# A change to a kernel

A Trainium2 kernel in raw Bass. Each change is traced through the code before it is run; then its result is given, and at the end why.

## The inputs

The reference program's inputs, by name, type and shape:

~~~text
x: float32 [2, 256, 512]
ctx_4096: float32 [2, 512, 512]
L0_xattn_x1_scale: float32 [1]
L0_xattn_x1_zp: float32 [1]
L0_xattn_x2_scale: float32 [1]
L0_xattn_x2_zp: float32 [1]
L0_ffn_c1_w: float32 [16, 512]
L0_ffn_c2_w: float32 [1792, 16]
L0_ffn_w1: float32 [1792, 512]
L0_ffn_w2t: float32 [1792, 512]
L1_xattn_Wq: float32 [512, 4096]
L1_xattn_bq: float32 [4096]
L1_xattn_Wkv: float32 [512, 2048]
L1_xattn_bkv: float32 [2048]
L1_xattn_Wo: float32 [4096, 512]
L1_xattn_bo: float32 [512]
L1_ffn_route_w: float32 [8, 512]
L1_ffn_A: float32 [8, 16, 512]
L1_ffn_Bw: float32 [8, 512, 16]
~~~

## The kernel

This version passes the check below. Parts that the changes do not touch are left out, as marked.

~~~python
from contextlib import ExitStack
import concourse.bass as bass
from concourse import mybir
ALU = mybir.AluOpType
ACT = mybir.ActivationFunctionType
AX_X = mybir.AxisListType.X
F32 = mybir.dt.float32
F32R = mybir.dt.float32r
BF16 = mybir.dt.bfloat16
P = 128
BATCH, SEQ, DIM, CTX = 2, 256, 512, 512
TOK = BATCH * SEQ
TT = TOK // P
KD = DIM // P
MT = CTX // P
INTER, BLK, RANK = 1792, 32, 16
CHUNK = 256
NCHUNK = INTER // CHUNK
CI = CHUNK // P
NHEAD, NKV, HDIM = 32, 8, 128
G = NHEAD // NKV
EXP, ER = 8, 128
EPS = 1e-5
QMAX = 255.0
CENTRE = 128.0
ROUND = 1.5 * 2.0 ** 23
SCALE = 1.0 / HDIM ** 0.5
RING = 5
UNITS = 16
SETUP = (("ctx", 0, 0), ("ctx", 0, 1), ("xq", 0), ("ctx", 0, 2), ("xq", 1), ("col", 0), ("ctx", 0, 3), ("xq", 2), ("xq", 3),
         ("c2", 0), ("col", 1), ("c1",), ("c2", 1), ("c2", 2), ("c2", 3), ("bias",), ("ctx", 1, 0), ("ctx", 1, 1),
         ("ctx", 1, 2), ("ctx", 1, 3))
SETUP_BANKS = 4
C2_PIECES = -(-INTER // 512)
def xattn_ffn_kernel(nc: bass.Bass, x_in, ctx_in, s1_in, z1_in, s2_in, z2_in, c1_in, c2_in, w1_in, w2_in,
                     wq_in, bq_in, wkv_in, bkv_in, wo_in, bo_in, route_in, a_in, bw_in, out):
    with ExitStack() as ctx:
        def sbuf(stack, name, shape, dt):
            return stack.enter_context(nc.sbuf_tensor(name, shape, dt))
        def pair(stack, name, shape):
            return (sbuf(stack, name + "_hi", shape, F32R), sbuf(stack, name + "_lo", shape, F32R))
        def sem(name):
            return ctx.enter_context(nc.semaphore(name))
        x = sbuf(ctx, "x", [P, TT, DIM], F32)
        ctxT = pair(ctx, "ctxT", [P, KD, BATCH * CTX])
        xT = pair(ctx, "xT", [P, KD, TOK])
        bo_row = sbuf(ctx, "bo_row", [P, DIM], F32)
        ident = sbuf(ctx, "ident", [P, P], F32)
        ident_b = sbuf(ctx, "ident_b", [P, P], BF16)
        ones_b = sbuf(ctx, "ones_b", [P, P], BF16)
        bias_all = sbuf(ctx, "bias_all", [P, 48], F32)
        bias_q = sbuf(ctx, "bias_q", [P, G], F32)
        bias_k = sbuf(ctx, "bias_k", [P, 1], F32)
        bias_v = sbuf(ctx, "bias_v", [P, 1], F32)
        stats = sbuf(ctx, "stats", [P, TT, 6], F32)
# ... lines 56 to 133 left out
        bank = [ctx.enter_context(nc.psum_tensor(f"bank{i}", [P, 512], F32)) for i in range(8)]
        ld_scal, ld_c1, ld_c2, ld_bias, ld_bo = (sem(f"ld_{n}") for n in ("scal", "c1", "c2", "bias", "bo"))
        ld_x = [sem(f"ld_x{b}") for b in range(BATCH)]
        ld_ctx = [sem(f"ld_ctx{b}") for b in range(BATCH)]
# ... lines 138 to 141 left out
        dve_step = sem("dve_step")
        setup_made, setup_read = sem("setup_made"), sem("setup_read")
        c1T_lo, c2_spread, c2_made = sem("c1T_lo"), sem("c2_spread"), sem("c2_made")
        scales_ready, ctx_scaled, ctx_clipped, x_quant = (
            sem(n) for n in ("scales_ready", "ctx_scaled", "ctx_clipped", "x_quant"))
        ctx_quant = [sem(f"ctx_quant{b}") for b in range(BATCH)]
        row_summed, ab_made, ctxT_lo = sem("row_summed"), sem("ab_made"), sem("ctxT_lo")
        var_made, sqrt_made, xn_made = sem("var_made"), sem("sqrt_made"), sem("xn_made")
        xT_made, xT_hi, xT_lo = sem("xT_made"), sem("xT_hi"), sem("xT_lo")
        t_made, t_hi, t_lo = sem("t_made"), sem("t_hi"), sem("t_lo")
        raT_made, raT_read, bT_made, bT_read = sem("raT_made"), sem("raT_read"), sem("bT_made"), sem("bT_read")
# ... lines 153 to 158 left out
        oh_turned, oh_read = sem("oh_turned"), sem("oh_read")
        y_made = sem("y_made")
        w_hi, w_lo = sem("w_hi"), sem("w_lo")
        proj_made, proj_hi, proj_read = sem("proj_made"), sem("proj_hi"), sem("proj_read")
# ... lines 163 to 170 left out
        x_rows = x_in.rearrange("b (t p) d -> p (b t) d", p=P)
        out_rows = out.rearrange("b (t p) d -> p (b t) d", p=P)
        ctx_rows = ctx_in.rearrange("b (t p) d -> b p t d", p=P)
        w1_rows = w1_in.rearrange("(c i p) d -> c p i d", i=CI, p=P)
        w2_rows = w2_in.rearrange("(c i p) d -> c p i d", i=CI, p=P)
        wq_cols = wq_in.rearrange("(k p) n -> k p n", p=P)
        wkv_cols = wkv_in.rearrange("(k p) n -> p k n", p=P)
        wo_rows = wo_in.rearrange("(g j p) d -> g j p d", j=G, p=P)
        def s_bank(u):
            return bank[(0, 1, 6, 7)[u % 4]][:, :]
        def o_bank(quad):
            return bank[4 + quad % 2][:, :]
        def set_bank(idx):
            return bank[(0, 1, 6, 7, 2, 3, 6, 7, 6, 7)[idx]][:, :]
        def early_bank(b):
            return bank[5 + b][:, :]
        def out_bank(t, last):
            return bank[((0, 1, 6, 7) if last else (6, 7, 5, 5))[t]][:, :]
        def setup_count(*job):
            return SETUP.index(job) + 1
        def x_bank(n, kk):
            return bank[((0, 3, 5, 6), (2, 3, 4, 5))[n][kk]][:, :]
        def flat(tile):
            return tile[:, :, :].rearrange("p a b -> p (a b)")
        def c2_piece(i):
            at, n = 512 * i, min(512, INTER - 512 * i)
            return c2_stack[:, at:at + n], ctx_work[:, i, 0:n]
        def hidden(b):
            return bank[4 + b][:, 0:2 * (ER + EXP)].rearrange("p (t n) -> p t n", t=2)
        def mm3(dst, left, right, start, stop, sl=None, sr=None):
            nc.tensor.matmul(dst, left(0), right(0), start=start, stop=False)
            nc.tensor.matmul(dst, left(0), right(1), start=False, stop=False)
            return nc.tensor.matmul(dst, left(1), right(0), start=False, stop=stop)
        block = ctx.enter_context(nc.Block())
        @block.sync
        def _(sp):
            for b in range(BATCH):
                sp.dma_start(x[:, 2 * b:2 * b + 2, :], x_rows[:, 2 * b:2 * b + 2, :]).then_inc(ld_x[b], 16)
            for i, src in enumerate((s1_in, s2_in, z1_in, z2_in)):
                sp.dma_start(scal[:, i:i + 1], src.rearrange("(a n) -> a n", a=1).to_broadcast([P, 1])).then_inc(ld_scal, 16)
            for b in range(BATCH):
                sp.dma_start(ctx_raw[:, b * MT:(b + 1) * MT, :], ctx_rows[b]).then_inc(ld_ctx[b], 16)
            sp.wait_ge(pool_const, 1)
# ... lines 214 to 221 left out
            def weight(n, src, slot, shaped=False):
                if not isinstance(n, int) or n >= RING:
                    sp.wait_ge(w_lo, n - RING + 1)
                dst = w_raw[:, slot, :]
                if shaped:
                    dst = dst.rearrange("p (k n) -> p k n", k=KD)
                sp.dma_start(dst, src).then_inc(ld_w[slot], 16)
            def projection_weights(n0, s0, g, parts=range(2 + KD)):
                for i in parts:
                    if i == 0:
                        weight(n0, wkv_cols[:, :, bass.ts(g, HDIM)], s0 % RING, True)
                    elif i == 1:
                        weight(n0 + 1, wkv_cols[:, :, bass.ds(g * HDIM + NKV * HDIM, HDIM)], (s0 + 1) % RING, True)
                    else:
                        weight(n0 + i, wq_cols[i - 2, :, bass.ts(g, G * HDIM)], (s0 + i) % RING)
            def chunk_weights(c):
                sp.wait_ge(w1T_made, 2 * c)
                sp.dma_start(w1_raw[:, :, :], w1_rows[c]).then_inc(ld_w1, 16)
                sp.wait_ge(w2_lo, c)
                sp.dma_start(w2_raw[:, :, :], w2_rows[c]).then_inc(ld_w2, 16)
            projection_weights(0, 0, 0, range(RING))
            chunk_weights(1)
            projection_weights(0, 0, 0, range(RING, 2 + KD))
            with sp.Fori(2, NCHUNK) as c:
                chunk_weights(c)
            def out_weights(n0, s0, g):
                for j in range(G):
                    weight(n0 + j, wo_rows[g, j], (s0 + j) % RING)
# ... lines 250 to 264 left out
        def _(pool):
# ... lines 266 to 277 left out
            def low_half(n, slot, dst_hi, dst_lo, shaped=False):
                pool.wait_ge(w_hi, n + 1)
                src = w_raw[:, slot, :]
                if shaped:
                    src = src.rearrange("p (k n) -> p k n", k=KD)
                nc.gpsimd.tensor_tensor(dst_lo, src, dst_hi, ALU.subtract).then_inc(w_lo, 1)
            def projection_low(n0, s0, i):
                hi, lo = ((w[:, :, :] for w in wk) if i == 0 else (w[:, :, :] for w in wv) if i == 1 else
                          (w[:, i - 2, :] for w in wq))
                low_half(n0 + i, (s0 + i) % RING, hi, lo, i < 2)
# ... lines 288 to 297 left out
            for i in range(MT):
                pool.wait_ge(pool_step, 2 + i)
                nc.gpsimd.tensor_scalar(ctx_q[:, MT + i, :], ctx_work[:, MT + i, :], 1.0, -(ROUND + CENTRE), ALU.mult,
                                        ALU.add).then_inc(ctx_quant[1], 1)
            for job in SETUP:
                if job[0] == "c1":
                    pool.wait_ge(setup_read, setup_count(*job))
                    nc.gpsimd.tensor_tensor(flat(c1T[1]), h[:, 0, :], flat(c1T[0]),
                                            ALU.subtract).then_inc(c1T_lo, 1)
            for job in SETUP:
                if job[0] == "ctx":
                    pool.wait_ge(setup_read, setup_count(*job))
                    at = (slice(None), job[2], slice(job[1] * CTX, (job[1] + 1) * CTX))
                    nc.gpsimd.tensor_tensor(ctxT[1][at], ctxT_whole[at], ctxT[0][at],
                                            ALU.subtract).then_inc(ctxT_lo, 1)
            def w2_low(c):
                pool.wait_ge(w2_hi, c + 1)
                nc.gpsimd.tensor_tensor(w2[1][:, :, :], w2_raw[:, :, :], w2[0][:, :, :], ALU.subtract).then_inc(w2_lo, 1)
            w2_low(0)
            for i in range(6):
                projection_low(0, 0, i)
            with pool.Fori(1, NCHUNK) as c:
                w2_low(c)
            def normalise(g, u):
                pool.wait_ge(inv_made, UNITS * g + u + 1)
                nc.gpsimd.tensor_tensor(prob[:, u % 4, :], prob[:, u % 4, :], exp_inv[:, u:u + 1].to_broadcast([P, CTX]),
                                        ALU.mult).then_inc(prob_made, 1)
            def group(g, last):
                at = 6 if last else 12
                for u in range(UNITS):
                    normalise(g, u)
                    if not last:
                        for i in range(2 + KD):
                            if u == (0,0,2,4,6,8)[i]:
                                projection_low(6 + 10 * g, 6, i)
                    for j in range(G):
                        if u != ((9, 10, 11, 12) if last else (9, 11, 15, 15))[j]:
                            continue
                        low_half(at + 10 * g + j, (at + j) % RING, wo[0][:, j, :], wo[1][:, j, :])
            with pool.Fori(0, NKV - 1) as g:
                group(g, False)
            group(NKV - 1, True)
        @block.tensor
        def _(pe):
            def setup_job(n, job):
                if n >= SETUP_BANKS:
                    pe.wait_ge(setup_read, n - SETUP_BANKS + 1)
                to, kind = bank[n % SETUP_BANKS][:, :], job[0]
                if kind == "ctx":
                    b, kk = job[1:]
                    pe.wait_ge(ld_ctx[b], 16)
                    for m in range(MT):
                        ins = nc.tensor.transpose(to[:, m * P:(m + 1) * P], ctx_raw[:, b * MT + m, kk * P:(kk + 1) * P],
                                                  ident[:, :])
                elif kind == "xq":
                    pe.wait_ge(x_quant, job[1] + 1)
                    for kk in range(KD):
                        ins = nc.tensor.transpose(to.bitcast(BF16)[:, kk * P:(kk + 1) * P],
                                                  x_q[:, job[1], kk * P:(kk + 1) * P], ident_b[:, :])
                elif kind == "c1":
                    pe.wait_ge(ld_c1, 64)
                    for kk in range(KD):
                        ins = nc.tensor.transpose(to[:, kk * P:(kk + 1) * P], c1_rep[:, kk * P:(kk + 1) * P], ident[:, :])
                elif kind == "c2":
                    pe.wait_ge(c2_spread, 4)
                    for i in range(4 * job[1], min(4 * job[1] + 4, INTER // P)):
                        ins = nc.tensor.transpose(to[:, (i % 4) * P:(i % 4 + 1) * P],
                                                  c2_rep[:, i, :, :].rearrange("p a b -> p (a b)"), ident[:, :])
                elif kind == "bias":
                    pe.wait_ge(ld_bias, 32)
                    ins = nc.tensor.transpose(to[:, 0:48], bias_rows[:, :], ident[0:48, 0:48])
                else:
                    b = job[1]
                    pe.wait_ge(ctx_quant[b], MT)
                    for kk in range(MT):
                        ins = nc.tensor.matmul(to, ones_b[:, :], ctx_q[:, b * MT + kk, :],
                                               start=(kk == 0), stop=(kk == MT - 1))
                ins.then_inc(setup_made, 1)
            def quantised_product(b):
                pe.wait_ge(setup_read, setup_count("xq", 2 * b + 1))
                pe.wait_ge(ctx_quant[b], MT)
                for t in range(2 * b, 2 * b + 2):
                    for kk in range(MT):
                        ins = nc.tensor.matmul(bank[4 + t][:, :], xqT[:, kk, t * P:(t + 1) * P],
                                               ctx_q[:, b * MT + kk, :], start=(kk == 0), stop=(kk == MT - 1))
                    ins.then_inc(ab_made, 1)
            pe.wait_ge(pool_const, 6)
            for n, job in enumerate(SETUP):
                setup_job(n, job)
                if job == ("col", 0):
                    quantised_product(0)
                elif job == ("col", 1):
                    quantised_product(1)
            def x_transposed(n, kk):
                for t in range(TT):
                    if kk == 0:
                        pe.wait_ge(xn_made, TT * (n + 1) + t + 1)
                    ins = nc.tensor.transpose(x_bank(n, kk)[:, t * P:(t + 1) * P], xn[:, t, kk * P:(kk + 1) * P],
                                              ident[:, :])
                ins.then_inc(xT_made, 1)
            def transpose_w1(c, part):
                pe.wait_ge(ld_w1, 16 * (c + 1))
                if not isinstance(c, int) or c >= 1:
                    pe.wait_ge(h_masked, 2 * c - 1 + part)
                for kk in range(2):
                    for i in range(CI):
                        ins = nc.tensor.transpose(bank[1 + part][:, kk * CHUNK + i * P:kk * CHUNK + (i + 1) * P],
                                                  w1_raw[:, i, (2 * part + kk) * P:(2 * part + kk + 1) * P], ident[:, :])
                ins.then_inc(w1T_made, 1)
            def inter(c, half):
                if half == 0 and isinstance(c, int) and c == 0:
                    pe.wait_ge(t_lo, 1)
                    pe.wait_ge(c2_made, C2_PIECES)
                if half == 1:
                    pe.wait_ge(oh_step, 10 * c + 2)
                elif not isinstance(c, int) or c >= 1:
                    pe.wait_ge(oh_step, 10 * c - 3)
                for t in range(2 * half, 2 * half + 2):
                    ins = nc.tensor.matmul(bank[0][:, (t % 2) * CHUNK:(t % 2 + 1) * CHUNK], t_stack[:, t * P:(t + 1) * P],
                                           c2_stack[:, bass.ts(c, CHUNK)], start=True, stop=True)
                ins.then_inc(inter_made, 1)
            def turn_one_hot(c):
                pe.wait_ge(oh_step, 10 * c + 10)
                if not isinstance(c, int) or c >= 1:
                    pe.wait_ge(oh_read, c)
                for i in range(CI):
                    for t in range(TT):
                        ins = nc.tensor.transpose(bank[3][:, :].bitcast(BF16)[:, i * TOK + t * P:i * TOK + (t + 1) * P],
                                                  one_hot[:, t, i * P:(i + 1) * P], ident_b[:, :])
                ins.then_inc(oh_turned, 1)
            def up(c, i, between=None):
                if i == 0:
                    pe.wait_ge(w1T_lo, 2 * (c + 1))
                for kk in range(KD):
                    if kk == 2 and between is not None:
                        between()
                    ins = mm3(bank[1 + i][:, :], lambda s: w1T[s][:, kk, i * P:(i + 1) * P], lambda s: xT[s][:, kk, :],
                              kk == 0, kk == KD - 1)
                ins.then_inc(h_made, 1)
            def early_vT(b):
                pe.wait_ge(w_lo, 2)
                pe.wait_ge(ctxT_lo, 2 * KD)
                for kk in range(KD):
                    ins = mm3(early_bank(b), lambda s: wv[s][:, kk, :], lambda s: ctxT[s][:, kk, b * CTX:(b + 1) * CTX],
                              kk == 0, kk == KD - 1)
                ins.then_inc(early_made, 1)
            def down(c, i, first, last, tiles=range(TT)):
                pe.wait_ge(hT_lo, 2 * c + i + 1)
                for t in tiles:
                    mm3(bank[4 + t][:, :], lambda s: hT[s][:, i, t * P:(t + 1) * P], lambda s: w2[s][:, i, :],
                        first and i == 0, last and i == CI - 1).then_inc(y_made, 1)
            def chunk(c, first, last):
                def one_hots():
                    turn_one_hot(c)
                    if not last:
                        inter(c + 1, 0)
                up(c, 0, between=(lambda: inter(c, 0)) if first else one_hots)
                if first:
                    up(c, 1)
                    inter(c, 1)
                    early_vT(0)
                    turn_one_hot(c)
                    inter(c + 1, 0)
                    early_vT(1)
                else:
                    up(c, 1)
                if not last:
                    transpose_w1(c + 1, 0)
                pe.wait_ge(w2_lo, c + 1)
                if first:
                    pe.wait_ge(early_read, BATCH)
                if last:
                    for t in range(TT):
                        down(c, 0, first, last, (t,))
                        down(c, 1, first, last, (t,))
                else:
                    down(c, 0, first, last)
                    inter(c + 1, 1)
                    transpose_w1(c + 1, 1)
                    down(c, 1, first, last)
            pe.wait_ge(setup_read, len(SETUP))
            transpose_w1(0, 0)
            transpose_w1(0, 1)
            for kk in range(KD):
                x_transposed(0, kk)
            pe.wait_ge(c1T_lo, 1)
            for kk in range(KD):
                pe.wait_ge(xT_lo, kk + 1)
                ins = mm3(bank[4][:, :], lambda s: c1T[s][:, kk, :], lambda s: xT[s][:, kk, :], kk == 0, kk == KD - 1)
            ins.then_inc(t_made, 1)
            chunk(0, True, False)
            with pe.Fori(1, NCHUNK - 1) as c:
                chunk(c, False, False)
            chunk(NCHUNK - 1, False, True)
            def project(idx, base, g, left, right):
                if idx < 4 and g is not None:
                    pe.wait_ge(exp_made, UNITS * g + 13 + idx)
                elif idx >= 4:
                    pe.wait_ge(proj_read, base + (3, 4, 7, 8)[idx - 6])
                for kk in range(KD):
                    ins = mm3(set_bank(idx), lambda s: left(s, kk), lambda s: right(s, kk), kk == 0, kk == KD - 1)
                ins.then_inc(proj_made, 3 if g is None and idx == 1 else 1)
            def project_k(b, base, g):
                project(b, base, g, lambda s, kk: wk[s][:, kk, :], lambda s, kk: ctxT[s][:, kk, b * CTX:(b + 1) * CTX])
            def project_vT(b, base, g):
                project(2 + b, base, g, lambda s, kk: wv[s][:, kk, :], lambda s, kk: ctxT[s][:, kk, b * CTX:(b + 1) * CTX])
            def project_q(head, base, g):
                project(6 + head, base, g, lambda s, kk: wq[s][:, kk, head * HDIM:(head + 1) * HDIM],
                        lambda s, kk: xT[s][:, kk, :])
            def transpose_v(b, base, g):
                pe.wait_ge(proj_read, base + 3 + b)
                if g is None:
                    pe.wait_ge(xT_lo, KD + 1 + b)
                else:
                    pe.wait_ge(pT_lo, UNITS * g + 15 + b)
                for m in range(MT):
                    ins = nc.tensor.transpose(set_bank(4 + b)[:, m * P:(m + 1) * P],
                                              vT[:, b * CTX + m * P:b * CTX + (m + 1) * P], ident[:, :])
                ins.then_inc(proj_made, 1)
            def weights_ready(n):
                pe.wait_ge(w_lo, n)
            def scores(g, u):
                quad, j = u // 4, u % 4
                b, head, lt = quad // 2, 2 * (quad % 2) + j // 2, j % 2
                if lt == 0 and b == 0:
                    pe.wait_ge(proj_read, 10 * g + 7 + head)
                if u >= 4:
                    pe.wait_ge(exp_made, UNITS * g + u - 3)
                elif u >= 2:
                    pe.wait_ge(wo_added, 4 * g + u - 1)
                    pe.wait_ge(proj_read, 10 * g + 7 + u)
                at = b * SEQ + lt * P
                mm3(s_bank(u), lambda s: q[s][:, head, at:at + P], lambda s: k[s][:, b * CTX:(b + 1) * CTX],
                    True, True).then_inc(s_made, 1)
            def transpose_p(g, u):
                pe.wait_ge(prob_made, UNITS * g + u + 1)
                if u >= 2:
                    pe.wait_ge(pT_lo, UNITS * g + u - 1)
                for m in range(MT):
                    ins = nc.tensor.transpose(bank[2 + u % 2][:, m * P:(m + 1) * P], prob[:, u % 4, m * P:(m + 1) * P],
                                              ident[:, :])
                ins.then_inc(pT_made, 1)
            def values(g, quad, m):
                b = quad // 2
                if m == 0:
                    pe.wait_ge(pT_lo, UNITS * g + 4 * quad + 4)
                    if quad >= 2:
                        pe.wait_ge(o_lo, 4 * g + quad - 1)
                    if quad == 1:
                        pe.wait_ge(wo_added, 4 * g + 4)
                ins = mm3(o_bank(quad), lambda s: v[s][:, b * MT + m, :], lambda s: probT[quad % 2][s][:, m, :],
                          m == 0, m == MT - 1)
                if m == MT - 1:
                    ins.then_inc(o_made, 1)
            def output(g, t, last):
                pe.wait_ge(o_lo, 4 * g + (2 if t < 2 else 4))
                if last:
                    pe.wait_ge(exp_made, UNITS * g + 13 + t)
                elif t < 2:
                    pe.wait_ge(proj_read, 10 * g + 19 + t)
                for j in range(G):
                    output_part(g, t, j, last)
            def output_part(g, t, j, last):
                if t == 3 and j == 0 and not last:
                    pe.wait_ge(wo_added, 4 * g + 7)
                ins = mm3(out_bank(t, last), lambda s: o[s][:, j, t * P:(t + 1) * P], lambda s: wo[s][:, j, :],
                          j == 0, j == G - 1)
                if j == G - 1:
                    ins.then_inc(wo_made, 1)
            def last_weights():
                pe.wait_ge(ld_last, 16 * (2 + KD))
                for kk in range(KD):
                    if kk >= 2:
                        pe.wait_ge(raT_read, kk - 1)
                    nc.tensor.transpose(bank[2 + kk % 2][:, 0:ER], a_raw[:, kk * P:(kk + 1) * P], ident[:, :])
                    nc.tensor.transpose(bank[2 + kk % 2][:, ER:ER + EXP], r_raw[:, kk * P:(kk + 1) * P],
                                        ident[0:EXP, 0:EXP]).then_inc(raT_made, 1)
                pe.wait_ge(o_lo, 4 * NKV - 1)
                for j in range(KD):
                    ins = nc.tensor.transpose(bank[4][:, j * P:(j + 1) * P], b_raw[:, j, :], ident[:, :])
                ins.then_inc(bT_made, 1)
            def group_head(g, first):
                for u in range(2, 7):
                    scores(g, u)
                    if u >= 3:
                        transpose_p(g, u - 3)
                        if not first:
                            output_part(g - 1, 3, u - 3, False)
            def group_rest(g, last):
# ... lines 587 to 592 left out
                values(g, 2, 1)
                if not last:
                    weights_ready(12 + 10 * g)
                    project_k(0, base, g)
                else:
                    weights_ready(10 + 10 * g)
                    output(g, 0, True)
# ... lines 600 to 602 left out
                transpose_p(g, 15)
                if not last:
                    project_k(1, base, g)
                    project_vT(0, base, g)
                    project_vT(1, base, g)
                else:
                    output(g, 1, True)
                for m in range(MT):
                    values(g, 3, m)
                if last:
                    last_weights()
                if not last:
                    transpose_v(0, base, g)
                    transpose_v(1, base, g)
                    for head in range(G):
                        project_q(head, base, g)
                    weights_ready(16 + 10 * g)
                    output(g, 0, False)
                    scores(g + 1, 0)
                    output(g, 1, False)
                    scores(g + 1, 1)
                    output(g, 2, False)
                else:
                    output(g, 2, True)
                    output(g, 3, True)
            project_k(0, 0, None)
            project_k(1, 0, None)
            for kk in range(KD):
                x_transposed(1, kk)
            transpose_v(0, 0, None)
            transpose_v(1, 0, None)
            weights_ready(6)
            pe.wait_ge(xT_lo, 2 * KD)
            project_q(0, 0, None)
            project_q(1, 0, None)
            scores(0, 0)
            scores(0, 1)
            project_q(2, 0, None)
            project_q(3, 0, None)
            group_head(0, True)
            with pe.Fori(0, NKV - 1) as g:
                group_rest(g, False)
                group_head(g + 1, False)
            group_rest(NKV - 1, True)
            for b in range(BATCH):
                for t in (2 * b, 2 * b + 1):
                    pe.wait_ge(xn_made, 3 * TT + t + 1)
                    pe.wait_ge(raT_read, KD)
                    for kk in range(KD):
                        ins = nc.tensor.transpose(bank[t][:, kk * P:(kk + 1) * P], xn_last[:, t, kk * P:(kk + 1) * P], ident[:, :])
                    ins.then_inc(xT3_made, 1)
                pe.wait_ge(bT_read, 1)
                for t in (2 * b, 2 * b + 1):
                    pe.wait_ge(xT3_read, t + 1)
                    for kk in range(KD):
                        ins = nc.tensor.matmul(hidden(b)[:, t % 2, :], xT3[:, t, kk * P:(kk + 1) * P], raT[:, kk, :],
                                               start=(kk == 0), stop=(kk == KD - 1))
                ins.then_inc(routed, 1)
            for b in range(BATCH):
                pe.wait_ge(gated, b + 1)
                for t in (2 * b, 2 * b + 1):
                    ins = nc.tensor.transpose(bank[6 + b][:, (t % 2) * P:(t % 2 + 1) * P], wh[:, t, :], ident[:, :])
                ins.then_inc(whT_made, 1)
                pe.wait_ge(whT_read, b + 1)
                for t in (2 * b, 2 * b + 1):
                    nc.tensor.matmul(bank[t][:, :], whT[:, t * P:(t + 1) * P], bT[:, :], start=True, stop=True)\
                        .then_inc(out_made, 1)
        @block.scalar
        def _(act):
            def root(n, tiles=slice(0, TT)):
                act.wait_ge(var_made, n + 1)
                nc.scalar.activation(ln_b[:, tiles], ln_a[:, tiles], ACT.Sqrt).then_inc(sqrt_made, 1)
            def weight_high(turn, slot, dst, shaped=False):
                act.wait_ge(ld_w[slot], 16 * turn)
                src = w_raw[:, slot, :]
                if shaped:
                    src = src.rearrange("p (k n) -> p k n", k=KD)
                nc.scalar.copy(dst, src).then_inc(w_hi, 1)
            def projection_high(turns, s0, i):
                dst = wk[0][:, :, :] if i == 0 else wv[0][:, :, :] if i == 1 else wq[0][:, i - 2, :]
                weight_high(turns + (s0 + i) // RING + 1, (s0 + i) % RING, dst, i < 2)
            root(0)
            for n, job in enumerate(SETUP):
                kind, src = job[0], bank[n % SETUP_BANKS][:, :]
                if job == ("ctx", 0, 3):
                    act.wait_ge(pool_const, 2)
                    act.wait_ge(ld_c2, 16)
                    for r in range(4):
                        nc.scalar.copy(c2_rep[:, :, r, 0:RANK], c2_raw[:, :, :]).then_inc(c2_spread, 1)
                if job == ("ctx", 1, 2):
                    root(1)
                act.wait_ge(setup_made, n + 1)
                if kind == "ctx":
                    at = (slice(None), job[2], slice(job[1] * CTX, (job[1] + 1) * CTX))
                    nc.scalar.copy(ctxT[0][at], src)
                    nc.scalar.copy(ctxT_whole[at], src).then_inc(setup_read, 1)
                elif kind == "xq":
                    t = job[1]
                    nc.scalar.copy(xqT[:, :, t * P:(t + 1) * P],
                                   src[:, 0:256].bitcast(BF16).rearrange("p (k n) -> p k n", k=KD)).then_inc(setup_read, 1)
                    if t >= 1:
                        act.wait_ge(row_summed, t)
                    nc.scalar.activation(h[:, 0, :], x_q[:, t, :], ACT.Identity,
                                         accum_out=row_sum[:, t:t + 1]).then_inc(row_summed, 1)
                elif kind == "c1":
                    nc.scalar.copy(flat(c1T[0]), src)
                    act.wait_ge(row_summed, TT)
                    nc.scalar.copy(h[:, 0, :], src).then_inc(setup_read, 1)
                elif kind == "c2":
                    hi, whole = c2_piece(job[1])
                    nc.scalar.copy(hi, src[:, 0:whole.shape[1]])
                    nc.scalar.copy(whole, src[:, 0:whole.shape[1]]).then_inc(setup_read, 1)
                elif kind == "bias":
                    nc.scalar.copy(bias_all[:, :], src[:, 0:48]).then_inc(setup_read, 1)
                else:
                    nc.scalar.activation(col_add[:, job[1], :], src, ACT.Identity, scale=derived[:, 5:6]).then_inc(setup_read, 1)
            def x_high(n):
                for kk in range(KD):
                    act.wait_ge(xT_made, KD * n + kk + 1)
                    nc.scalar.copy(xT[0][:, kk, :], x_bank(n, kk)).then_inc(xT_hi, 1)
            def w1_high(c, part):
                act.wait_ge(w1T_made, 2 * c + part + 1)
                nc.scalar.copy(w1T[0][:, 2 * part:2 * part + 2, :],
                               bank[1 + part][:, :].rearrange("p (k n) -> p k n", k=2)).then_inc(w1T_hi, 1)
            def early_vT_copy(b):
                act.wait_ge(early_made, b + 1)
                nc.scalar.copy(vT[:, b * CTX:(b + 1) * CTX], early_bank(b)).then_inc(early_read, 1)
            def h_high(c, i):
                act.wait_ge(h_masked, 2 * c + i + 1)
                nc.scalar.copy(hT[0][:, i, :], h[:, i, :]).then_inc(hT_hi, 1)
            def chunk(c, first, last):
                if not first:
                    act.wait_ge(y_made, 8 * c)
                act.wait_ge(ld_w2, 16 * (c + 1))
                nc.scalar.copy(w2[0][:, :, :], w2_raw[:, :, :]).then_inc(w2_hi, 1)
                if first:
                    for i in range(RING):
                        if i == 2:
                            act.wait_ge(ctxT_lo, 2 * KD)
                        projection_high(0, 0, i)
                    early_vT_copy(0)
                act.wait_ge(oh_turned, c + 1)
                nc.scalar.copy(flat(one_hotT), bank[3][:, :].bitcast(BF16)).then_inc(oh_read, 1)
                h_high(c, 0)
                if first:
                    early_vT_copy(1)
                if not last:
                    w1_high(c + 1, 0)
                h_high(c, 1)
                if not last:
                    w1_high(c + 1, 1)
# ... lines 754 to 764 left out
            def k_high(s, b):
                if b == 0:
                    act.wait_ge(bias_set, 2 * s + 2)
                act.wait_ge(proj_made, 10 * s + b + 1)
                nc.scalar.activation(k[0][:, b * CTX:(b + 1) * CTX], set_bank(b), ACT.Identity,
                                     bias=bias_k[:, 0:1]).then_inc(proj_hi, 1)
            def v_high(s, b):
                act.wait_ge(proj_made, 10 * s + 5 + b)
                nc.scalar.copy(v[0][:, b * MT:(b + 1) * MT, :],
                               set_bank(4 + b).rearrange("p (m d) -> p m d", m=MT)).then_inc(proj_hi, 1)
            def q_high(s, head):
                act.wait_ge(proj_made, 10 * s + 7 + head)
                nc.scalar.activation(q[0][:, head, :], set_bank(6 + head), ACT.Identity,
                                     bias=bias_q[:, head:head + 1]).then_inc(proj_hi, 1)
            root(2)
            k_high(0, 0)
# ... lines 781 to 784 left out
            def exponentials(g, u):
                act.wait_ge(max_made, UNITS * g + u + 1)
                nc.scalar.activation(prob[:, u % 4, :], s_bank(u), ACT.Exp, bias=neg_bias[:, u:u + 1],
                                     scale=SCALE, accum_out=exp_sum[:, u:u + 1]).then_inc(exp_made, 1)
            def p_high(g, u):
                quad, j = u // 4, u % 4
                if quad >= 2 and j == 0:
                    act.wait_ge(o_made, 4 * g + quad - 1)
                act.wait_ge(pT_made, UNITS * g + u + 1)
                nc.scalar.copy(probT[quad % 2][0][:, :, j * P:(j + 1) * P],
                               bank[2 + u % 2][:, :].rearrange("p (m n) -> p m n", m=MT)).then_inc(pT_hi, 1)
            def o_high(g, quad):
                b, hp = quad // 2, quad % 2
                if quad == 0:
                    act.wait_ge(bv_set, g + 1)
                act.wait_ge(o_made, 4 * g + quad + 1)
                nc.scalar.activation(o[0][:, 2 * hp:2 * hp + 2, b * SEQ:(b + 1) * SEQ],
                                     o_bank(quad).rearrange("p (h n) -> p h n", h=2), ACT.Identity,
                                     bias=bias_v[:, 0:1]).then_inc(o_hi, 1)
            def group(g, last):
                at = 6 if last else 12
# ... lines 806 to 864 left out
        def _(dve):
            steps = [0]
            def link(ins):
                steps[0] += 1
                ins.then_inc(dve_step, 1)
                dve.wait_ge(dve_step, steps[0])
            def note(ins):
                steps[0] += 1
                ins.then_inc(dve_step, 1)
            def noted():
                dve.wait_ge(dve_step, steps[0])
# ... lines 876 to 882 left out
            def tile_moments(t):
                note(nc.vector.bn_stats(stats[:, t, :], x[:, t, :]))
                noted()
                note(nc.vector.bn_aggr(moments[:, t, :], stats[:, t, :]))
            def layer_norm(n, tiles=range(TT), between=None):
                at = slice(tiles[0], tiles[-1] + 1)
                noted()
                nc.vector.tensor_scalar(ln_a[:, at], moments[:, at, 1], EPS, None, ALU.add).then_inc(var_made, 1)
                dve.wait_ge(sqrt_made, n + 1)
                link(nc.vector.reciprocal(ln_c[:, at], ln_b[:, at]))
# ... lines 893 to 901 left out
            def quantise(work, to, scale, zero):
                link(nc.vector.tensor_scalar(work, work, scale, zero, ALU.mult, ALU.add))
                link(nc.vector.tensor_scalar(work, work, 0.0, QMAX, ALU.max, ALU.min))
                return nc.vector.tensor_scalar(to, work, ROUND, ROUND + CENTRE, ALU.add, ALU.subtract)
# ... lines 906 to 918 left out
            for t in range(TT):
                dve.wait_ge(xn_made, t + 1)
                quantise(xn[:, t, :], x_q[:, t, :], derived[:, 0:1], scal[:, 2:3]).then_inc(x_quant, 1)
                if t == 1:
                    for i in range(BATCH * MT):
# ... lines 924 to 926 left out
                        if i >= 1 and i <= MT:
                            dve.wait_ge(ctx_clipped, i)
                            nc.vector.tensor_scalar(ctx_q[:, i - 1, :], ctx_work[:, i - 1, :], ROUND, ROUND + CENTRE, ALU.add,
                                                    ALU.subtract).then_inc(ctx_quant[0], 1)
            dve.wait_ge(scales_ready, 1)
            for b in range(BATCH):
                at = slice(2 * b, 2 * b + 2)
                dve.wait_ge(row_summed, 2 * b + 2)
                link(nc.vector.tensor_scalar(row_add[:, at], row_sum[:, at], derived[:, 6:7], derived[:, 7:8], ALU.mult,
                                             ALU.add))
                dve.wait_ge(setup_read, setup_count("col", b))
                for t in range(2 * b, 2 * b + 2):
                    note(nc.vector.scalar_tensor_tensor(x[:, t, :], x[:, t, :], row_add[:, t:t + 1], col_add[:, b, :],
                                                        ALU.add, ALU.add))
                noted()
                for t in range(2 * b, 2 * b + 2):
                    dve.wait_ge(ab_made, t + 1)
                    link(nc.vector.scalar_tensor_tensor(x[:, t, :], bank[4 + t][:, :], derived[:, 2:3], x[:, t, :],
                                                        ALU.mult, ALU.add))
                    tile_moments(t)
            layer_norm(1)
            def x_low(n, kk):
                dve.wait_ge(xT_hi, KD * n + kk + 1)
                nc.vector.tensor_tensor(xT[1][:, kk, :], x_bank(n, kk), xT[0][:, kk, :], ALU.subtract)\
                    .then_inc(xT_lo, 1)
            def c2_together(i):
                dve.wait_ge(setup_read, setup_count("c2", i))
                hi, whole = c2_piece(i)
                nc.vector.scalar_tensor_tensor(hi, hi, neg_lo_c[:, 0:1], whole, ALU.mult,
                                               ALU.add).then_inc(c2_made, 1)
            def w1_low(c, part):
                dve.wait_ge(w1T_hi, 2 * c + part + 1)
                nc.vector.tensor_tensor(w1T[1][:, 2 * part:2 * part + 2, :],
                                        bank[1 + part][:, :].rearrange("p (k n) -> p k n", k=2),
                                        w1T[0][:, 2 * part:2 * part + 2, :], ALU.subtract).then_inc(w1T_lo, 1)
            def first_maxima(c, half, between=None):
                s0 = 10 * c + 5 * half
                scores = bank[0][:, :].rearrange("p (n j) -> p n j", j=BLK)
# ... lines 965 to 967 left out
                nc.vector.tensor_tensor(oh_eq[:, :, :], scores, oh_max[:, :].unsqueeze(2).to_broadcast([P, 16, BLK]),
                                        ALU.is_equal).then_inc(oh_step, 1)
                if between is not None:
                    between()
                dve.wait_ge(oh_step, s0 + 2)
# ... lines 973 to 979 left out
            def mask(c, i):
                if i == 0:
                    dve.wait_ge(oh_read, c + 1)
                dve.wait_ge(h_made, 2 * c + i + 1)
                nc.vector.scalar_tensor_tensor(h[:, i, :], bank[1 + i][:, :], 0.0, one_hotT[:, i, :],
                                               ALU.max, ALU.mult).then_inc(h_masked, 1)
            def h_low(c, i):
                dve.wait_ge(hT_hi, 2 * c + i + 1)
                nc.vector.tensor_tensor(hT[1][:, i, :], h[:, i, :], hT[0][:, i, :], ALU.subtract).then_inc(hT_lo, 1)
            def low_then_mask(c):
                h_low(c, 0)
                mask(c, 1)
            def chunk(c, last):
                mask(c, 0)
                if last:
                    low_then_mask(c)
                    h_low(c, 1)
                else:
                    first_maxima(c + 1, 0, between=lambda: low_then_mask(c))
                    h_low(c, 1)
                    w1_low(c + 1, 0)
                    first_maxima(c + 1, 1, between=lambda: w1_low(c + 1, 1))
            c2_together(0)
            for kk in range(KD):
                x_low(0, kk)
            w1_low(0, 0)
            w1_low(0, 1)
            for i in range(1, C2_PIECES):
                c2_together(i)
            dve.wait_ge(t_hi, 1)
            nc.vector.scalar_tensor_tensor(t_stack[:, :], t_stack[:, :], neg_lo_t[:, 0:1], bank[4][:, :],
                                           ALU.mult, ALU.add).then_inc(t_lo, 1)
            first_maxima(0, 0)
            first_maxima(0, 1)
            with dve.Fori(0, NCHUNK - 1) as c:
                chunk(c, False)
            chunk(NCHUNK - 1, True)
            for t in range(TT):
                dve.wait_ge(y_made, 8 * (NCHUNK - 1) + 2 * (t + 1))
                nc.vector.tensor_tensor(x[:, t, :], bank[4 + t][:, :], x[:, t, :], ALU.add).then_inc(wo_added, 1)
                dve.wait_ge(wo_added, t + 1)
                tile_moments(t)
            layer_norm(2)
            def set_biases(s):
                nc.vector.tensor_copy(bias_q[:, :], bias_all[:, bass.ds(G * s, G)]).then_inc(bias_set, 1)
                nc.vector.tensor_copy(bias_k[:, :], bias_all[:, bass.ds(NHEAD + s, 1)]).then_inc(bias_set, 1)
            def k_low(s, b):
                if b == 0:
                    dve.wait_ge(bias_set, 2 * s + 2)
                dve.wait_ge(proj_hi, 8 * s + b + 1)
                nc.vector.scalar_tensor_tensor(k[1][:, b * CTX:(b + 1) * CTX], set_bank(b), bias_k[:, 0:1],
                                               k[0][:, b * CTX:(b + 1) * CTX], ALU.add, ALU.subtract)\
                    .then_inc(proj_read, 3 if isinstance(s, int) and s == 0 and b == 1 else 1)
            def vT_copy(s, b):
                dve.wait_ge(proj_made, 10 * s + 3 + b)
                nc.vector.tensor_copy(vT[:, b * CTX:(b + 1) * CTX], set_bank(2 + b)).then_inc(proj_read, 1)
            def v_low(s, b):
                dve.wait_ge(proj_hi, 8 * s + 3 + b)
                nc.vector.tensor_tensor(v[1][:, b * MT:(b + 1) * MT, :], set_bank(4 + b).rearrange("p (m d) -> p m d", m=MT),
                                        v[0][:, b * MT:(b + 1) * MT, :], ALU.subtract).then_inc(proj_read, 1)
            def q_low(s, head):
                dve.wait_ge(proj_hi, 8 * s + 5 + head)
                nc.vector.scalar_tensor_tensor(q[1][:, head, :], set_bank(6 + head), bias_q[:, head:head + 1],
                                               q[0][:, head, :], ALU.add, ALU.subtract).then_inc(proj_read, 1)
            def row_max(g, u):
                dve.wait_ge(s_made, UNITS * g + u + 1)
                nc.vector.tensor_reduce(neg_max[:, u:u + 1], s_bank(u), AX_X, ALU.max, negate=True).then_inc(nb_made, 1)
                dve.wait_ge(nb_made, UNITS * g + u + 1)
                nc.vector.tensor_scalar(neg_bias[:, u:u + 1], neg_max[:, u:u + 1], SCALE, None, ALU.mult).then_inc(max_made, 1)
            def inverse(g, u):
                dve.wait_ge(exp_made, UNITS * g + u + 1)
                nc.vector.reciprocal(exp_inv[:, u:u + 1], exp_sum[:, u:u + 1]).then_inc(inv_made, 1)
            def p_low(g, u):
                quad, j = u // 4, u % 4
                dve.wait_ge(pT_hi, UNITS * g + u + 1)
                nc.vector.tensor_tensor(probT[quad % 2][1][:, :, j * P:(j + 1) * P],
                                        bank[2 + u % 2][:, :].rearrange("p (m n) -> p m n", m=MT),
                                        probT[quad % 2][0][:, :, j * P:(j + 1) * P], ALU.subtract).then_inc(pT_lo, 1)
            def o_low(g, quad):
                b, hp = quad // 2, quad % 2
                if quad == 0:
                    dve.wait_ge(bv_set, g + 1)
                dve.wait_ge(o_hi, 4 * g + quad + 1)
                at = (slice(None), slice(2 * hp, 2 * hp + 2), slice(b * SEQ, (b + 1) * SEQ))
                nc.vector.scalar_tensor_tensor(o[1][at], o_bank(quad).rearrange("p (h n) -> p h n", h=2), bias_v[:, 0:1],
                                               o[0][at], ALU.add, ALU.subtract).then_inc(o_lo, 1)
            def add_output(g, t, last):
                dve.wait_ge(wo_added, 4 * g + t + 1)
                dve.wait_ge(wo_made, 4 * g + t + 1)
                nc.vector.tensor_tensor(x[:, t, :], out_bank(t, last), x[:, t, :], ALU.add).then_inc(wo_added, 1)
            def moments_after_output(t):
                dve.wait_ge(wo_added, 4 * NKV + t + 1)
                tile_moments(t)
            def group_head(g, first):
                nc.vector.tensor_copy(bias_v[:, :], bias_all[:, bass.ds(NHEAD + NKV + g, 1)]).then_inc(bv_set, 1)
                for u in range(2, 7):
                    row_max(g, u)
                    inverse(g, u - 1)
                    if u >= 3:
                        p_low(g, u - 3)
                if not first:
                    add_output(g - 1, 3, False)
            def group_rest(g, last):
# ... lines 1083 to 1120 left out
                else:
# ... lines 1122 to 1124 left out
                    layer_norm(4, range(2, TT))
            dve.wait_ge(setup_read, setup_count("bias"))
            set_biases(0)
            k_low(0, 0)
# ... lines 1129 to 1171 left out
_INS = ["x", "ctx_4096", "L0_xattn_x1_scale", "L0_xattn_x1_zp", "L0_xattn_x2_scale", "L0_xattn_x2_zp", "L0_ffn_c1_w",
        "L0_ffn_c2_w", "L0_ffn_w1", "L0_ffn_w2t", "L1_xattn_Wq", "L1_xattn_bq", "L1_xattn_Wkv", "L1_xattn_bkv",
        "L1_xattn_Wo", "L1_xattn_bo", "L1_ffn_route_w", "L1_ffn_A", "L1_ffn_Bw"]
_OUTS = [((BATCH, SEQ, DIM), "float32")]
def kernel(**inputs):
# ... lines 1177 to 1182 left out
    for name in _INS:
        a = _np.ascontiguousarray(inputs[name])
        arrays[f"in_{name}_dram"] = a
        args.append(nc.dram_tensor(f"in_{name}_dram", a.shape, _mybir.dt.from_np(a.dtype), kind="ExternalInput").ap())
    for i, (shape, dtype) in enumerate(_OUTS):
        dt = _mybir.dt.from_np(_np.dtype(dtype))
        args.append(nc.dram_tensor(f"out_{i}_dram", shape, dt, kind="ExternalOutput").ap())
# ... lines 1190 to 1194 left out
~~~

## The check

Each version is built for the chip and then run in the instruction-level simulator with its race detector on. The run must end, and the outputs must be finite and agree with the reference within bounds. A version can fail by a data race, a semaphore race, a deadlock, NaN or inf, wrong values, a read of memory that it has not written, or a refusal by the build. The simulator fills memory that was never written with NaN and refuses most reads of bytes that still belong to an earlier tile.

## Change 1, to the kernel above

~~~diff
--- before.py
+++ after.py
@@ -27,10 +27,11 @@
 SCALE = 1.0 / HDIM ** 0.5
 RING = 5
 UNITS = 16
-SETUP = (("ctx", 0, 0), ("ctx", 0, 1), ("xq", 0), ("ctx", 0, 2), ("xq", 1), ("col", 0), ("ctx", 0, 3), ("xq", 2), ("xq", 3),
-         ("c2", 0), ("col", 1), ("c1",), ("c2", 1), ("c2", 2), ("c2", 3), ("bias",), ("ctx", 1, 0), ("ctx", 1, 1),
+SETUP = (("ctx", 0, 0), ("ctx", 0, 1), ("xq", 0), ("ctx", 0, 2), ("xq", 1), ("ctx", 0, 3), ("col", 0), ("xq", 2), ("xq", 3),
+         ("col", 1), ("c1",), ("c2", 0), ("c2", 1), ("c2", 2), ("c2", 3), ("bias",), ("ctx", 1, 0), ("ctx", 1, 1),
          ("ctx", 1, 2), ("ctx", 1, 3))
 SETUP_BANKS = 4
+LAST_DOWN = ((0, 1), (2,), (3,))
 C2_PIECES = -(-INTER // 512)
 def xattn_ffn_kernel(nc: bass.Bass, x_in, ctx_in, s1_in, z1_in, s2_in, z2_in, c1_in, c2_in, w1_in, w2_in,
                      wq_in, bq_in, wkv_in, bkv_in, wo_in, bo_in, route_in, a_in, bw_in, out):
@@ -189,7 +190,7 @@
         def setup_count(*job):
             return SETUP.index(job) + 1
         def x_bank(n, kk):
-            return bank[((0, 3, 5, 6), (2, 3, 4, 5))[n][kk]][:, :]
+            return bank[((0, 3, 5, 6), (6, 7, 4, 5))[n][kk]][:, :]
         def flat(tile):
             return tile[:, :, :].rearrange("p a b -> p (a b)")
         def c2_piece(i):
@@ -373,21 +374,18 @@
                         ins = nc.tensor.matmul(to, ones_b[:, :], ctx_q[:, b * MT + kk, :],
                                                start=(kk == 0), stop=(kk == MT - 1))
                 ins.then_inc(setup_made, 1)
-            def quantised_product(b):
-                pe.wait_ge(setup_read, setup_count("xq", 2 * b + 1))
-                pe.wait_ge(ctx_quant[b], MT)
-                for t in range(2 * b, 2 * b + 2):
-                    for kk in range(MT):
-                        ins = nc.tensor.matmul(bank[4 + t][:, :], xqT[:, kk, t * P:(t + 1) * P],
-                                               ctx_q[:, b * MT + kk, :], start=(kk == 0), stop=(kk == MT - 1))
-                    ins.then_inc(ab_made, 1)
+            def quantised_product(t):
+                pe.wait_ge(setup_read, setup_count("xq", t))
+                pe.wait_ge(ctx_quant[t // 2], MT)
+                for kk in range(MT):
+                    ins = nc.tensor.matmul(bank[4 + t][:, :], xqT[:, kk, t * P:(t + 1) * P],
+                                           ctx_q[:, t // 2 * MT + kk, :], start=(kk == 0), stop=(kk == MT - 1))
+                ins.then_inc(ab_made, 1)
             pe.wait_ge(pool_const, 6)
             for n, job in enumerate(SETUP):
                 setup_job(n, job)
-                if job == ("col", 0):
-                    quantised_product(0)
-                elif job == ("col", 1):
-                    quantised_product(1)
+                for t in {("col", 0): (0,), ("xq", 2): (1,), ("col", 1): (2, 3)}.get(job, ()):
+                    quantised_product(t)
             def x_transposed(n, kk):
                 for t in range(TT):
                     if kk == 0:
@@ -467,9 +465,9 @@
                 if first:
                     pe.wait_ge(early_read, BATCH)
                 if last:
-                    for t in range(TT):
-                        down(c, 0, first, last, (t,))
-                        down(c, 1, first, last, (t,))
+                    for tiles in LAST_DOWN:
+                        down(c, 0, first, last, tiles)
+                        down(c, 1, first, last, tiles)
                 else:
                     down(c, 0, first, last)
                     inter(c + 1, 1)
@@ -495,6 +493,8 @@
                 elif idx >= 4:
                     pe.wait_ge(proj_read, base + (3, 4, 7, 8)[idx - 6])
                 for kk in range(KD):
+                    if g is None and idx == 6:
+                        pe.wait_ge(xT_lo, KD + kk + 1)
                     ins = mm3(set_bank(idx), lambda s: left(s, kk), lambda s: right(s, kk), kk == 0, kk == KD - 1)
                 ins.then_inc(proj_made, 3 if g is None and idx == 1 else 1)
             def project_k(b, base, g):
@@ -506,9 +506,7 @@
                         lambda s, kk: xT[s][:, kk, :])
             def transpose_v(b, base, g):
                 pe.wait_ge(proj_read, base + 3 + b)
-                if g is None:
-                    pe.wait_ge(xT_lo, KD + 1 + b)
-                else:
+                if g is not None:
                     pe.wait_ge(pT_lo, UNITS * g + 15 + b)
                 for m in range(MT):
                     ins = nc.tensor.transpose(set_bank(4 + b)[:, m * P:(m + 1) * P],
@@ -632,7 +630,6 @@
             transpose_v(0, 0, None)
             transpose_v(1, 0, None)
             weights_ready(6)
-            pe.wait_ge(xT_lo, 2 * KD)
             project_q(0, 0, None)
             project_q(1, 0, None)
             scores(0, 0)
@@ -684,12 +681,12 @@
             root(0)
             for n, job in enumerate(SETUP):
                 kind, src = job[0], bank[n % SETUP_BANKS][:, :]
-                if job == ("ctx", 0, 3):
+                if kind == "c1":
                     act.wait_ge(pool_const, 2)
                     act.wait_ge(ld_c2, 16)
                     for r in range(4):
                         nc.scalar.copy(c2_rep[:, :, r, 0:RANK], c2_raw[:, :, :]).then_inc(c2_spread, 1)
-                if job == ("ctx", 1, 2):
+                if job == ("ctx", 1, 1):
                     root(1)
                 act.wait_ge(setup_made, n + 1)
                 if kind == "ctx":
@@ -1015,7 +1012,7 @@
                 chunk(c, False)
             chunk(NCHUNK - 1, True)
             for t in range(TT):
-                dve.wait_ge(y_made, 8 * (NCHUNK - 1) + 2 * (t + 1))
+                dve.wait_ge(y_made, 8 * (NCHUNK - 1) + (3, 4, 6, 8)[t])
                 nc.vector.tensor_tensor(x[:, t, :], bank[4 + t][:, :], x[:, t, :], ALU.add).then_inc(wo_added, 1)
                 dve.wait_ge(wo_added, t + 1)
                 tile_moments(t)
~~~

### Trace

1. The hunks, in order.
 - `SETUP`: `("ctx",0,3)` moves ahead of `("col",0)`, and `("c2",0)` moves behind `("c1",)`. `LAST_DOWN` is added. Touches banks 0-3 and `setup_made`/`setup_read` counts.
 - `x_bank`: second row becomes banks 6, 7, 4, 5 in place of 2, 3, 4, 5.
 - `quantised_product`: takes one tile `t`, called after col 0 (t=0), xq 2 (t=1), col 1 (t=2,3). Banks 4-7, `ab_made`.
 - `chunk`: last `down` calls follow `LAST_DOWN`; `y_made` order changes.
 - `project`: for `g is None and idx == 6`, a wait on `xT_lo` per `kk`.
 - `transpose_v`: the `g is None` wait on `xT_lo` goes. The wait `xT_lo, 2 * KD` before `project_q` goes.
 - ScalarE: `c2_spread` copies move from ctx(0,3) to c1; `root(1)` moves from ctx(1,2) to ctx(1,1).
 - VectorE: `y_made` thresholds become base + (3, 4, 6, 8).

2. New positions n: ctx00 0, ctx01 1, xq0 2, ctx02 3, xq1 4, ctx03 5, col0 6, xq2 7, xq3 8, col1 9, c1 10, c2 at 11-14, bias 15, ctx1* at 16-19. That is twenty jobs, as before. PE and ScalarE both enumerate `SETUP` and use `n % SETUP_BANKS`. Every ScalarE branch gives `setup_read` exactly one increment. PE at n waits `setup_read >= n-3`: n=4 waits 1 (bank 0 read), n=10 waits 7 (col0 in bank 2 read), n=19 waits 16. The printed users elsewhere go through `setup_count` or `len(SETUP)`, so their thresholds follow the list.

3. Does the new list close a cycle? col0 waits `ctx_quant[0] >= 4`, made by VectorE inside its `t == 1` branch; that loop waits for xn and for `ctx_clipped`, whose producer is left out but is in no printed ScalarE setup branch. xq2 waits `x_quant >= 3`, which VectorE reaches after that loop without waiting on `ab_made` or `setup_read` in printed lines. col1 waits `ctx_quant[1] >= 4` from GpSimd, which comes before its c1 wait. No cycle among these.

4. `quantised_product(0)` waits `setup_read >= 3`, so xq0 is copied into `xqT`. t=1 waits 5 (xq1 is n=4), t=2 waits 8, t=3 waits 9. Each count is met by jobs already issued. The `ctx_q` operand is `t // 2 * MT + kk`: 0-3 for t=0,1 and 4-7 for t=2,3, guarded by `ctx_quant[t // 2]`. `ab_made` rises in order t=0..3, and VectorE waits `t + 1`. For b=0 VectorE may wait on `ab_made >= 2`, which needs xq2 issued; it has already produced `x_quant` 4 by then. Closed.

5. Is `c2_rep` ready when transposed? PE at n=11 waits `c2_spread >= 4`; ScalarE makes the four before it waits for `setup_made >= 11`. PE reaches c1 (n=10) without needing the spread. No deadlock, and all four bands are written first. The declarations of `c2_rep` and `c2_raw` are in left-out lines, so any aliasing there cannot be examined.

6. The c2 copies write `ctx_work[:, 0..3, :]`, also read by VectorE's rounding into `ctx_q`. ScalarE reaches n=11 after `setup_made >= 7`, which PE gives only after `ctx_quant[0] >= 4`. The write after read is ordered. GpSimd reads `ctx_work[:, 4..7]`, disjoint. On c1, `h[:, 0, :]` is overwritten only after `row_summed >= TT`, and all four sums precede n=10.

7. `root(1)` now stops ScalarE before n=17. It needs `var_made` 2, so VectorE needs `row_summed` 4, `setup_read` 10 and `ab_made` 4. ScalarE has then given `setup_read` 17; PE's products for t=2,3 need 9. Nothing before VectorE's `var_made` needs ctx(1,1) in the printed part. `layer_norm` is partly left out; its increment of `var_made` and wait on `sqrt_made` are printed.

8. `LAST_DOWN`, c=6, base 48. Pair (0,1) at i=0 gives 49, 50; at i=1 gives 51 (t=0), 52 (t=1). Tile 2 gives 53, 54; tile 3 gives 55, 56. VectorE's thresholds are 51, 52, 54, 56: each is the i=1 matmul of its tile. Matmuls complete in program order, as the Trainium skill's TensorE page states, so a count identifies its matmul. VectorE reads bank 4 while PE may write 5, which is another bank. `down(c, 1)` waits `hT_lo >= 14`, given by `h_low(c, 1)` before the adds: no cycle.

9. `x_bank(1, 0)` and `(1, 1)` are banks 6 and 7, last used by the down sums of tiles 2 and 3. PE waits `xn_made >= 9` before its first write. VectorE has passed the loop with `wo_added >= t + 1` for all four tiles before `layer_norm(2)`, so both banks are read out. The intervening `project_k` calls use banks 0 and 1.

10. `transpose_v(b, 0, None)` writes `set_bank(4)` = bank 2 and `set_bank(5)` = bank 3, with only `proj_read >= 3 + b` left. `k_low(0, 1)` increments by 3, so the value 4 serves both. Old contents: bank 2 held `up(6, 1)`, read by `mask`, then `h_masked`, `hT_hi`, `hT_lo`, on which PE waited before the last `down`. Bank 3 held the turned one-hots, read by ScalarE with `oh_read`; `mask(6, 0)` waits that, then the same chain. The new x transposes no longer touch 2 or 3, so the removed `xT_lo` wait protected nothing that remains. `vT` comes from `early_vT_copy`, and PE waited `early_read >= 2` in chunk 0.

11. Could v's destination alias something from the earlier phase? `v_high` follows `proj_made >= 5`, after PE waited `xn_made` 12 and after its x transposes. PE reads are earlier in PE order and VectorE's final adds are behind `xn_made`. `proj_made` before it is 1 + 3 = 4, so 5 and 6 are v's.

12. `project_q(0)` writes bank 6, now shared with `x_bank(1, 0)`. Its kk=0 trip waits `xT_lo >= 5`; `x_low(1, 0)` reads bank 6 after `xT_hi >= 5`, so ScalarE and VectorE reads are both complete. kk=1..3 wait 6, 7, 8, matching each new `xT` slice. `project_q(1)` writes bank 7 after PE has passed 8, so `x_low(1, 1)` is done. Later `project_q` calls inherit that wait by program order. Inside `Fori`, `g is not None` leaves the code as before. The order of VectorE's `x_low(1, ·)` and ScalarE's `x_high(1)` sits in left-out lines; their own printed waits need only the already issued transposes.

13. No fault was found. The riskiest new access is the first matmul of `project_q(0)` into bank 6 while the second x transposition is still being read; `pe.wait_ge(xT_lo, KD + kk + 1)` at kk=0 closes it. The remaining doubt is storage shared by the moved `c2_spread` copies in unseen declarations. The forecast is a pass.

Verdict before the run: it passes the check (chance of passing: 89 in 100).

### Result

The version passed the check.

## Why change 1 passed

A near version failed with a data race:

~~~text
PsumBankConflict: PSUM bank conflict (core 0): PE WRITE(bank6) and the earlier DVE READ(bank6) both use PSUM bank 6, partitions 0-31, and nothing orders them: the earlier instruction is DVE instruction #231 and engine PE is only synchronized with DVE instructions through #229.
Prior Instruction I-2715 : DVE TensorTensor wait:S[xT_hi]>=7 out=[dt.float32r@xT_lo_set+1024:[[2048, 128], [1, 512]]] in=[dt.float32@bank6_set:[[512, 128], [1, 512]], dt.float32r@xT_hi_set+1024:[[2048, 128], [1, 512]]] op=AluOpType.subtract  update:S[xT_lo]++1
[cut]
~~~

From that version to this one (the hunks that bear on the fault; 3 others are left out):

~~~diff
--- before.py
+++ after.py
@@ -191,5 +191,5 @@
             return SETUP.index(job) + 1
         def x_bank(n, kk):
-            return bank[((0, 3, 5, 6), (4, 5, 6, 7))[n][kk]][:, :]
+            return bank[((0, 3, 5, 6), (6, 7, 4, 5))[n][kk]][:, :]
         def flat(tile):
             return tile[:, :, :].rearrange("p a b -> p (a b)")
~~~

The easiest break is `project_q(0, 0, None)`. It writes `set_bank(6)`, which is bank 6, and the change removes the blanket `pe.wait_ge(xT_lo, 2 * KD)` before it. What remains is the per-slice wait `pe.wait_ge(xT_lo, KD + kk + 1)`, so the first matmul starts once `xT_lo` is 5, when only `x_low(1, 0)` has finished. That is safe only if no later `x_low(1, kk)` reads bank 6. The row `(6, 7, 4, 5)` makes it so. Bank 7 is read out by `xT_lo` 6, and `project_q(1, 0, None)` comes after PE has waited for 8.

The hunk printed as bearing on the fault leaves the wait in `project` alone; three other hunks are not printed. The near version differs there in the row `(4, 5, 6, 7)`, where bank 6 belongs to kk=2. Its message shows the VectorE read of bank 6, by the instruction that writes `xT_lo_set+1024` (slice 2), waiting `S[xT_hi]>=7`, so its completion takes `xT_lo` to 7. PE is synchronized only through #229, two instructions short of #231, which fits the wait for 5. The PE write is likely the first matmul of `project_q(0, 0, None)`; its instruction is not in the printed part.

The rule comes from the message, and the Trainium skill's PSUM page agrees: two engines on one bank and quadrant must be ordered.

The trace in hindsight. The forecast was right. Step 12 decided it: the kk=0 trip waits for 5, and `x_bank(1, 0)` is bank 6, so both readers of that bank are done. Step 10 closed the other removed wait, since banks 2 and 3 no longer receive the second x transposes. 

Steps 5 and 13 left possible aliasing in unseen declarations open, step 7 the partly printed `layer_norm`, and step 12 the unseen order of `x_high(1)` and `x_low(1, kk)`. The pass settles these for the simulated run; nothing was run on a chip.

To carry over. When one full wait is split into per-slice waits and the consumer first writes a bank that the slices are read from, check that it is the bank of the slice whose wait comes first, because the bank table and the thresholds must agree.
